# A change to a kernel

A Trainium2 kernel in raw Bass. Each change is traced through the code before it is run; then its result is given, and at the end why.

## The inputs

From the reference program:

~~~python
kernel_name = 'mk_lm_tower_d2_tok_ids256_r4_c89d5e'
~~~

The reference program's inputs, by name, type and shape:

~~~text
x: int32 [128, 128]
L0_tok_embed_table: float32 [25000, 150]
L0_tok_W1: float32 [75, 64]
L0_tok_b1: float32 [64]
L0_tok_W2: float32 [75, 64]
L0_tok_b2: float32 [64]
L0_tok_Wa: float32 [64, 1]
L0_tok_ba: float32 [1]
L0_attn_Wq: float32 [64, 64]
L0_attn_bq: float32 [64]
L0_attn_Wk: float32 [64, 64]
L0_attn_bk: float32 [64]
L0_attn_Wv: float32 [64, 64]
L0_attn_bv: float32 [64]
L0_attn_Wo: float32 [64, 64]
L0_attn_bo: float32 [64]
L0_ffn_ln1_w: float32 [64]
L0_ffn_ln2_w: float32 [64]
L0_ffn_wq: float32 [64, 64]
L0_ffn_wk: float32 [32, 64]
L0_ffn_wv: float32 [32, 64]
L0_ffn_wo: float32 [64, 64]
L0_ffn_router_w: float32 [8, 64]
L0_ffn_w1: float32 [8, 170, 64]
L0_ffn_w2: float32 [8, 64, 170]
L0_ffn_w3: float32 [8, 170, 64]
L1_attn_conv_w: float32 [64, 64, 5]
L1_attn_conv_b: float32 [64]
L1_attn_sqrt_beta: float32 [1, 1, 64]
L1_attn_ln_w: float32 [64]
L1_attn_ln_b: float32 [64]
L1_attn_q_w: float32 [64, 64]
L1_attn_q_b: float32 [64]
L1_attn_k_w: float32 [64, 64]
L1_attn_k_b: float32 [64]
L1_attn_v_w: float32 [64, 64]
L1_attn_v_b: float32 [64]
L1_attn_out_w: float32 [64, 64]
L1_attn_out_b: float32 [64]
L1_attn_gammas: float32 [8, 1, 1]
L1_ffn_attention_mask: float32 [8, 1, 1, 1024]
L1_ffn_wr: float32 [64, 1]
L1_ffn_br: float32 [1]
L1_ffn_w1: float32 [64, 256]
L1_ffn_b1: float32 [256]
L1_ffn_w2: float32 [256, 64]
L1_ffn_b2: float32 [64]
~~~

## The kernel

This version passes the check below. Parts that the changes do not touch are left out, as marked.

~~~python
from contextlib import ExitStack
import concourse.bass as bass
import numpy as np
from concourse import mybir
ALU = mybir.AluOpType
ACT = mybir.ActivationFunctionType
AX = mybir.AxisListType.X
F32 = mybir.dt.float32
BF16 = mybir.dt.bfloat16
I32 = mybir.dt.int32
P = 128
D = 64
GB = 4
W = GB * P
# ... lines 15 to 41 left out
def grouped(ap, width):
    return ap.rearrange("p (g w) -> p g w", w=width)
def over(ap, width):
    return ap[:, :, None].to_broadcast([ap.shape[0], ap.shape[1], width])
class Mem:
# ... lines 47 to 50 left out
    def ps(self, name, shape, dt=F32):
        return self.ctx.enter_context(self.nc.psum_tensor(name, shape, dt))
# ... lines 53 to 66 left out
def phase_embed_attend(nc, dram, H, ident, gathered, NB):
# ... lines 68 to 70 left out
    NG = NB // GB
    SLOTS = 4
# ... lines 73 to 76 left out
    with ExitStack() as ctx:
# ... lines 78 to 80 left out
        nothing = m.sb("nothing", [P, 2], I32)
# ... lines 82 to 104 left out
        mx = [m.sb(f"mx{u}", [P, GB]) for u in range(SLOTS)]
# ... lines 106 to 119 left out
        S = Signals(m, "a", SLOTS,
                    gpsimd="idx_staged settled bias_added",
                    tensor="rows0_turned rows1_turned projected x_turned y_made v_made scored p_turned attended",
                    scalar="rows0_kept gate_exp0 gate_exp log_var rstd_made xT_kept v_kept p_exp pT_kept",
                    vector="rows1_kept gate_plus gated part0 part1 h0_made stats moments centred yT_kept "
                           "max_made shifted live_made live_row inv_sum inv_live att_made h_made")
# ... lines 126 to 140 left out
        with nc.Block() as block:
# ... lines 142 to 180 left out
            def _(pe):
# ... lines 182 to 194 left out
                def body(unit):
# ... lines 196 to 232 left out
                    if on:
# ... lines 234 to 241 left out
                        done.then_inc(S["v_made"], 1)
                    on, n, u = unit(SCORE)
                    if on:
                        pe.wait_ge(S["yT_kept"], S.now(n))
                        pe.wait_ge(S["shifted"], S.before(n))
# ... lines 247 to 249 left out
                        done.then_inc(S["scored"], 1)
# ... lines 251 to 260 left out
            def _(act):
# ... lines 262 to 265 left out
                nc.scalar.activation(tokw[:, :, D], b_rows[0:KE, 0:2], ACT.Copy).then_inc(folded_sb, 1)
                nc.scalar.activation(qk[:], b_x[0:KX, 0:KX], ACT.Copy, scale=D ** -0.5)\
                    .then_inc(folded_sb, 1)
                nc.scalar.activation(vo[:, 0:D], b_y[0:KX, 0:D], ACT.Copy).then_inc(folded_sb, 1)
                nc.scalar.activation(nba[:], nba[:], ACT.Copy, scale=-1.0).then_inc(folded_sb, 1)
                act.wait_ge(folded_sb, 4)
                act.wait_ge(preset, 2 * SLOTS + 3)
                def body(unit):
                    on, n, u = unit(EXP)
                    if on:
                        act.wait_ge(S["shifted"], S.now(n))
                        nc.scalar.activation(pr[u][:], pr[u][:], ACT.Exp).then_inc(S["p_exp"], 1)
                    on, n, u = unit(CENTRE)
                    if on:
# ... lines 280 to 283 left out
                        nc.scalar.activation(rstd[u][:], rstd[u][:], ACT.Exp, scale=-0.5).then_inc(S["rstd_made"], 1)
                    on, n, u = unit(SCORE)
                    if on:
                        act.wait_ge(S["v_made"], S.now(n))
# ... lines 288 to 306 left out
                    if on:
                        act.wait_ge(S["p_turned"], S.now(n))
                        act.wait_ge(S["attended"], S.past(n))
                        nc.scalar.activation(pT[u][:], b_out[:], ACT.Copy).then_inc(S["pT_kept"], 1)
                    on, n, u = unit(TURN_X)
                    if on:
                        act.wait_ge(S["x_turned"], S.now(n))
                        act.wait_ge(S["scored"], S.past(n))
                        nc.scalar.activation(xT[u][0:D, :], b_x[0:D, :], ACT.Copy).then_inc(S["xT_kept"], 1)
                pipeline(act, body)
            @block.vector
            def _(dve):
# ... lines 319 to 326 left out
                def body(unit):
# ... lines 328 to 337 left out
                    if on:
                        dve.wait_ge(S["y_made"], S.now(n))
                        dve.wait_ge(S["scored"], S.past(n))
# ... lines 341 to 346 left out
                    if on7:
                        dve.wait_ge(S["scored"], S.now(n7))
                        nc.vector.tensor_reduce(mx[u7][:], grouped(b_s[:], P), AX, ALU.max).then_inc(S["max_made"], 1)
# ... lines 350 to 356 left out
                    if on7:
                        dve.wait_ge(S["max_made"], S.now(n7))
                        dve.wait_ge(S["p_turned"], S.past(n7))
                        nc.vector.tensor_tensor(grouped(pr[u7][:], P), grouped(b_s[:], P), over(mx[u7][:], P),
                                                ALU.subtract).then_inc(S["shifted"], 1)
# ... lines 362 to 406 left out
def phase_block_attention(nc, dram, H, rows, logits, sent, ident, NB):
    NH, HD, NKV = 4, 16, 2
    NE = dram["router"].shape[1]
    STRIP = P // NH
    NG = NB // GB
    NQ = 2 * NG
    HALF = W // 2
    KEPT = 6
    PT = 8
    with ExitStack() as ctx:
        m_ = Mem(nc, ctx)
# ... lines 418 to 437 left out
        mx = [m_.sb(f"b_mx{u}", [P, 2, GB]) for u in range(2)]
# ... lines 439 to 447 left out
        bS = m_.ps("b_S", [P, 2, 512])
# ... lines 449 to 454 left out
        U = {name: m_.sem(f"b_{name}") for name in
             ("scored", "max_made", "shifted", "exped", "turned", "pT_kept")}
        G = {name: m_.sem(f"bg_{name}") for name in
             ("summed", "mean_made", "centred", "squared", "spread", "log_var", "rstd_made", "x_made", "rstd_sq",
              "msq_made", "log_msq", "rms_made", "xn_made", "x_turned", "xT_kept", "q_made", "q_kept", "k0_made",
              "k0_kept", "k1_made", "k1_kept", "k_made", "v_made", "v_kept", "attended", "attT_kept", "back",
              "inv_sum", "y_made", "y_turned", "yT_kept", "out_made", "x2_made", "h_made", "squared2", "spread2",
              "log_ss", "rms2_made", "flat_half", "flat_made", "flat_turned", "flT_kept", "routed",
# ... lines 463 to 465 left out
        def there(n):
            return 0 <= n < NG
        def after(eng, name, n):
            if n >= 0:
                eng.wait_ge(G[name], min(n, NG - 1) + 1)
# ... lines 471 to 478 left out
        with nc.Block() as block:
# ... lines 480 to 493 left out
            def _(pool):
                pool.wait_ge(ready, READY)
                for K in range(FIRST, LAST + 1):
                    m, j = K // 2, K % 2
                    if j == 0:
                        n = m + 3
                        if there(n):
# ... lines 501 to 503 left out
                            pool.tensor_tensor(hc[n % 2][:], H[:, n * GB:(n + 1) * GB, :], over(mean[:], D),
                                               ALU.subtract).then_inc(G["centred"], 1)
# ... lines 506 to 537 left out
            def _(pe):
                pe.wait_ge(ready, READY)
                def scores(K):
                    m, j = K // 2, K % 2
                    s = m % 2
                    if j == 0:
                        pe.wait_ge(G["q_kept"], m + 1)
                        pe.wait_ge(G["k_made"], m + 1)
                    if K >= 1:
                        pe.wait_ge(U["shifted"], K)
                    for e in range(2):
                        nc.tensor.matmul(bS[:, e, :], ident_b[:], hide[:, None, :].to_broadcast([P, GB, P]),
                                         start=True, stop=False)
                    for b in range(GB):
                        half, c = place(b)
                        c = slice(half * HALF + c.start, half * HALF + c.stop)
                        for e in range(2):
                            r = slice(STRIP * (2 * j + e), STRIP * (2 * j + e + 1))
                            last = nc.tensor.matmul(bS[:, e, cols(b)], q[s][r, c], k0[s][r, c], start=False,
                                                    stop=(b == GB - 1))
                    last.then_inc(U["scored"], 1)
                def turn(K, e):
                    w = 2 * K + e
                    pe.wait_ge(U["exped"], K + 1)
# ... lines 562 to 674 left out
            def _(act):
                act.preload_act_table_set("natural_log_exp_and_others")
                act.wait_ge(ready, READY)
                def keep(K, e):
# ... lines 679 to 682 left out
                    nc.scalar.activation(pT[w % PT][:], bT[:], ACT.Copy).then_inc(U["pT_kept"], 1)
                for K in range(FIRST, LAST + 1):
                    m, j = K // 2, K % 2
                    if j == 0:
# ... lines 687 to 694 left out
                        if there(n):
                            act.wait_ge(G["y_turned"], n + 1)
                            after(act, "out_made", n - 1)
                            nc.scalar.activation(yT[:], XB[:, 0, 0:HALF], ACT.Copy).then_inc(G["yT_kept"], 1)
# ... lines 699 to 706 left out
                    else:
                        n = m - 1
                        if there(n):
                            act.wait_ge(G["attended"], n + 1)
                            after(act, "back", n - 1)
                            nc.scalar.activation(attT[:], bO[:], ACT.Copy).then_inc(G["attT_kept"], 1)
                        n = m + 2
                        if there(n):
                            act.wait_ge(G["x_turned"], n + 1)
                            after(act, "v_made", n - 2)
                            nc.scalar.activation(xT[n % 2][:], XA[:, 0, 0:HALF], ACT.Copy).then_inc(G["xT_kept"], 1)
# ... lines 718 to 720 left out
                        if there(n):
                            act.wait_ge(G["flat_turned"], n + 1)
                            after(act, "routed", n - 1)
                            nc.scalar.activation(flT[:], XB[:, 0, :], ACT.Copy).then_inc(G["flT_kept"], 1)
                        n = m + 1
                        if there(n):
                            act.wait_ge(G["v_made"], n + 1)
# ... lines 728 to 734 left out
                    if 0 <= K < NQ:
                        act.wait_ge(U["shifted"], K + 1)
                        nc.scalar.activation(pr[K % 2][:], pr[K % 2][:], ACT.Exp).then_inc(U["exped"], 1)
                    if j == 0:
                        n = m + 3
                        if there(n):
# ... lines 741 to 746 left out
                            nc.scalar.activation(rstd[:], rstd[:], ACT.Exp, scale=-0.5).then_inc(G["rstd_made"], 1)
                        n = m - 3
                        if there(n):
# ... lines 750 to 753 left out
                            nc.scalar.activation(ss2[:], ss2[:], ACT.Exp, scale=-0.5).then_inc(G["rms2_made"], 1)
                    else:
# ... lines 756 to 761 left out
                        if there(n):
# ... lines 763 to 766 left out
                            nc.scalar.activation(rms[:], rms[:], ACT.Exp, scale=-0.5).then_inc(G["rms_made"], 1)
            @block.vector
            def _(dve):
# ... lines 770 to 788 left out
                for K in range(FIRST, LAST + 1):
                    m, j = K // 2, K % 2
                    if j == 0:
# ... lines 792 to 802 left out
                        if there(n):
                            if n >= 2:
                                dve.wait_ge(U["scored"], 2 * (n - 1))
                            rope(n, q[n % 2], XB, rope_q, "q_made", "q_kept")
                    else:
                        n = m + 1
                        if there(n):
                            if n >= 2:
                                dve.wait_ge(U["scored"], 2 * (n - 1))
# ... lines 812 to 814 left out
                    if 0 <= K < NQ:
                        u = K % 2
                        dve.wait_ge(U["scored"], K + 1)
                        nc.vector.tensor_reduce(mx[u][:].rearrange("p e b -> p (e b)"),
                                                bS[:].rearrange("p e (b t) -> p (e b) t", t=P), AX, ALU.max)\
                            .then_inc(U["max_made"], 1)
                        dve.wait_ge(U["max_made"], K + 1)
                        if K >= 2:
                            dve.wait_ge(U["turned"], 2 * (K - 1))
                        nc.vector.tensor_tensor(pr[u][:].rearrange("p e (b t) -> p (e b) t", t=P),
                                                bS[:].rearrange("p e (b t) -> p (e b) t", t=P),
                                                over(mx[u][:].rearrange("p e b -> p (e b)"), P), ALU.subtract)\
                            .then_inc(U["shifted"], 1)
                    if j == 0:
                        n = m + 3
                        if there(n):
                            dve.wait_ge(G["squared"], n + 1)
                            after(dve, "msq_made", n - 1)
                            nc.vector.tensor_reduce(ss[:], sq[:], AX, ALU.add).then_inc(G["spread"], 1)
                        n = m - 3
                        if there(n):
                            dve.wait_ge(G["squared2"], n + 1)
                            after(dve, "flat_made", n - 1)
                            nc.vector.tensor_reduce(ss2[:], sq2[:], AX, ALU.add).then_inc(G["spread2"], 1)
# ... lines 839 to 861 left out
def phase_experts(nc, dram, rows, logits, slot, sent, back_rows, ident, NB):
    NE = dram["router"].shape[1]
# ... lines 864 to 866 left out
    HALF = P // 2
# ... lines 868 to 871 left out
    with ExitStack() as ctx:
        m = Mem(nc, ctx)
        ln2, rank = m.sb("e_ln2", [P, 1]), m.sb("rank", [P, NE])
        earlier, ones = m.sb("e_earlier", [P, P]), m.sb("e_ones", [P, P])
        tile_start, place = m.sb("e_tile_start", [P, NT]), m.sb("e_place", [P, 1])
        ex, tie, pick, both, first = [m.sb(f"e_{name}", [P, NB, NE]) for name in ("ex", "tie", "pick", "both", "first")]
# ... lines 878 to 897 left out
        shifted, exped, counted, summed = [m.sem(f"e_{name}") for name in ("shifted", "exped", "counted", "summed")]
# ... lines 899 to 910 left out
        def there(i):
            return 0 <= i < NT
        with nc.Block() as block:
# ... lines 914 to 1028 left out
            def _(act):
                act.preload_act_table_set("natural_log_exp_and_others")
                act.wait_ge(shifted, 1)
                nc.scalar.activation(ex[:], ex[:], ACT.Exp).then_inc(exped, 1)
# ... lines 1033 to 1041 left out
                for i in range(NT + 1):
# ... lines 1043 to 1053 left out
                    if there(i - 1):
# ... lines 1055 to 1057 left out
                        nc.scalar.activation(yT[(i - 1) % 2][:], bY[:, 0:TILE], ACT.Copy).then_inc(yT_kept, 1)
            @block.vector
            def _(dve):
# ... lines 1061 to 1068 left out
                nc.vector.tensor_tensor(ex[:], logits[:], over(top[:], NE), ALU.subtract).then_inc(shifted, 1)
# ... lines 1070 to 1095 left out
                dve.wait_ge(exped, 1)
# ... lines 1097 to 1103 left out
                step(nc.vector.tensor_tensor(ex[:], ex[:], tie[:], ALU.subtract))
                step(nc.vector.tensor_reduce(rows[:, :, 2 * D], tie[:], AX, ALU.add))
                step(nc.vector.tensor_reduce(rows[:, :, 2 * D + 1], ex[:], AX, ALU.add))
# ... lines 1107 to 1110 left out
                step(nc.vector.tensor_scalar(padded[:], over_r[:], WHOLE, float(TILE), ALU.subtract, ALU.mult))
                step(nc.vector.tensor_tensor_scan(ends[:], ones[:, 0:NP], padded[:], 0.0, ALU.mult, ALU.add))
                step(nc.vector.tensor_tensor(offset[:], ends[:], padded[:], ALU.subtract))
# ... lines 1114 to 1116 left out
                step(nc.vector.tensor_reduce(slot_f[:], upto[:].rearrange("p q b -> p b q"), AX, ALU.add))
# ... lines 1118 to 1120 left out
                step(nc.vector.tensor_reduce(pair_f[:], past, AX, ALU.add))
# ... lines 1122 to 1147 left out
def phase_decay_attention(nc, dram, H, slot, back_rows, ident, NB):
    HD, NH = 8, 8
# ... lines 1150 to 1153 left out
    HALF = P // 2
    SEG = 3 * P
    NG = NB // GB
    PAIRS = NH // 2
    NQ = NG * PAIRS
    KEEP_V, KEEP_P, KEEP_T, KEEP_M = 3, 3, 8, 2
    KEEP_Q, KEEP_D, KEEP_S = 3, 3, 3
    with ExitStack() as ctx:
        m_ = Mem(nc, ctx)
# ... lines 1163 to 1173 left out
        pos, posg = m_.sb("d_pos", [P, SEG]), m_.sb("d_posg", [P, NH, SEG])
        cont = m_.sb("d_cont", [P, 2 * SEG])
        hide_f, hide = m_.sb("d_hide_f", [P, SEG]), m_.sb("d_hide", [P, SEG], BF16)
# ... lines 1177 to 1184 left out
        hT, hTr = m_.sb("d_hT", [P, 2 * P]), m_.sb("d_hTr", [P, SEG])
# ... lines 1186 to 1188 left out
        mx, mx2 = [[m_.sb(f"d_{name}{u}", [P, 2, 2, 2]) for u in range(2)] for name in ("mx", "mx2")]
        rtot = [m_.sb(f"d_rtot{u}", [P, 2, 2, 2]) for u in range(2)]
        ex = [m_.sb(f"d_ex{u}", [P, 2, SEG]) for u in range(2)]
        decay = [m_.sb(f"d_decay{u}", [P, 2, SEG]) for u in range(KEEP_D)]
        later = [m_.sb(f"d_later{u}", [P, 1 + 2 * SEG]) for u in range(2)]
        p2 = [m_.sb(f"d_p2{u}", [P, 2, SEG]) for u in range(KEEP_P)]
        sc = [m_.sb(f"d_sc{u}", [P, 2, SEG]) for u in range(KEEP_S)]
# ... lines 1196 to 1202 stand in the diff
        fetched = [m_.sem(f"d_fetched{u}") for u in range(KEEP_M)]
        U = {name: m_.sem(f"d_{name}") for name in
             ("scored", "copied", "max_made", "shifted", "exped", "scanned", "inv_total", "placed", "scaled", "log_done",
              "root_done", "decay_made", "weighed", "max2_made", "shifted2", "turned", "pT_kept")}
        Q = {name: m_.sem(f"dq_{name}") for name in ("near_done", "attended", "attT_kept", "back", "inv_sum", "y_made")}
        G = {name: m_.sem(f"dg_{name}") for name in
             ("joined", "summed", "mean_made", "centred", "squared", "spread", "log_var", "rstd_made", "xn_made", "biased",
              "zb_made", "squared2", "spread2", "log_var2", "rstd2_made", "hn_made", "x_turned", "h_turned", "xT_kept",
              "hT_kept", "hTr_kept", "filtered", "q_made", "q_kept", "k_made", "k_kept", "v_made", "v_kept", "y_turned",
# ... lines 1212 to 1214 left out
        FIRST, LAST = -24, NQ + 8
        def there(n):
            return 0 <= n < NG
        def step_there(K):
            return 0 <= K < NQ
        def quad_there(i):
            return 0 <= i < NQ // 2
        def after(eng, name, n):
            if n >= 0:
                eng.wait_ge(G[name], min(n, NG - 1) + 1)
        def long(tile):
            return tile[:, :, 0:2 * P].rearrange("p e (g t) -> p e g t", t=P)
        def short(tile):
            return tile[:, :, 2 * P:SEG].rearrange("p e (g t) -> p e g t", t=HALF)
        def wide(small, which, width):
            return small[:, which][:, :, :, None].to_broadcast([P, 2, 2, width])
        with nc.Block() as block:
# ... lines 1232 to 1239 left out
            def _(pool):
                pool.wait_ge(ready, READY)
                for K in range(FIRST, LAST + 1):
                    m, j = K // PAIRS, K % PAIRS
                    if step_there(K - 1):
                        u, d, h = (K - 1) % 2, (K - 1) % KEEP_D, 2 * ((K - 1) % PAIRS)
                        pool.wait_ge(U["scanned"], K)
                        if K - 1 >= KEEP_D:
                            pool.wait_ge(U["weighed"], K - KEEP_D)
                        pool.tensor_tensor(decay[d][:], later[u][:, 0:2 * SEG].rearrange("p (e s) -> p e s", e=2),
# ... lines 1250 to 1252 left out
                        pool.tensor_tensor(long(decay[d]), long(decay[d]), wide(rtot[u], 1, P), ALU.mult)
                        pool.tensor_tensor(short(decay[d]), short(decay[d]), wide(rtot[u], 0, HALF), ALU.mult)\
# ... lines 1255 to 1262 left out
                    if step_there(K - 2):
                        u, w = (K - 2) % 2, (K - 2) % KEEP_P
                        pool.wait_ge(U["max2_made"], 2 * (K - 1))
                        pool.tensor_tensor(long(p2[w]), long(p2[w]), wide(mx2[u], 1, P), ALU.subtract)
                        pool.tensor_tensor(short(p2[w]), short(p2[w]), wide(mx2[u], 0, HALF), ALU.subtract)\
                            .then_inc(U["shifted2"], 1)
                    n = m + 5
                    if j == 2 and there(n):
                        pool.wait_ge(fetched[n % KEEP_M], 16 * GB * (n // KEEP_M + 1))
# ... lines 1272 to 1284 stand in the diff
                            after(pool, "squared", n - 1)
                            pool.tensor_scalar(mean[:], mean[:], 1.0 / D, None, ALU.mult).then_inc(G["mean_made"], 1)
                            pool.wait_ge(G["mean_made"], n + 1)
                            pool.tensor_tensor(hc[:], H[:, n * GB:(n + 1) * GB, :], over(mean[:], D), ALU.subtract)\
                                .then_inc(G["centred"], 1)
# ... lines 1290 to 1308 left out
            def _(pe):
                pe.wait_ge(loaded, 16 * LOADS)
                nc.tensor.matmul(X0[0:3, :], lnb[:], wqk[:], start=True, stop=True)
# ... lines 1312 to 1315 left out
                def scores(K, bank):
                    m, j = K // PAIRS, K % PAIRS
                    s, c = m % KEEP_Q, j // 2
                    for e in range(2):
                        nc.tensor.matmul(bank[:, e, 0:SEG], ident_b[:], hide[:], start=True, stop=False)
                    for g, S in ((0, 1), (1, 1), (0, 0), (1, 0)):
                        cols = slice(g * P, (g + 1) * P) if S else slice(2 * P + g * HALF, 2 * P + (g + 1) * HALF)
                        keys = slice(g * P + (0 if S else HALF), (g + 1) * P)
                        for e in range(2):
                            r = slice(STRIP * (j % 2 * 2 + e), STRIP * (j % 2 * 2 + e) + 2 * HD)
                            last = nc.tensor.matmul(bank[:, e, cols],
                                                    qT[s][r, c, (2 * g + S) * P:(2 * g + S + 1) * P],
                                                    kT[s][r, c, keys], start=False, stop=(g == 1 and S == 0))
                    return last
                def turn(K, e):
# ... lines 1331 to 1336 left out
                    for t in range(3):
                        last = nc.tensor.transpose(bT[:, t * P:(t + 1) * P], p2[K % KEEP_P][:, e, t * P:(t + 1) * P],
                                                   ident[:])
                    last.then_inc(U["turned"], 1)
                def values(i):
# ... lines 1342 to 1347 left out
                    def weigh_values(g, S):
                        rows = slice(0, P) if S else slice(g * HALF, (g + 1) * HALF)
                        for side in range(2):
                            b = 2 * g + side
                            at = (g * P if S else 2 * P) + side * HALF
                            for e in range(QUAD):
                                last = nc.tensor.matmul(bO[e * STRIP:(e + 1) * STRIP,
                                                           b * P + S * HALF:b * P + (S + 1) * HALF],
                                                        vs[rows, b if S else GB + side, QUAD * c + e, :],
                                                        pT[(QUAD * i + e) % KEEP_T][rows, at:at + HALF],
# ... lines 1358 to 1371 left out
                        cols = slice((2 * which + c) * P, (2 * which + c + 1) * P)
                        out = bank[:, c * 2 * P:(c + 1) * 2 * P]
                        nc.tensor.matmul(out, bias[:, cols], ones[:], start=(c == 0), stop=False)
                        last = nc.tensor.matmul(out, wqk[:, cols], rows, start=False, stop=(c == 1))
                    return last
# ... lines 1377 to 1390 stand in the diff
                        turn(K - 3, 0)
                    if j == 0 and there(m + 2):
                        pe.wait_ge(G["xT_kept"], m + 3)
                        after(pe, "h_made", m - 3)
                        after(pe, "k_kept", m)
# ... lines 1396 to 1400 left out
                    if j == 2:
                        if there(m + 1):
                            pe.wait_ge(G["q_kept"], 2 * (m + 2))
                            pe.wait_ge(G["hTr_kept"], m + 2)
                            for g in range(2):
                                nc.tensor.matmul(X0[:, g * P:(g + 1) * P], hTr[:, g * P:(g + 1) * P], wv[:],
                                                 start=True, stop=True)
                            nc.tensor.matmul(X0[:, 2 * P:SEG], hTr[:, 2 * P:SEG], wv[:], start=True, stop=True)\
                                .then_inc(G["v_made"], 1)
                        if there(m - 2):
                            pe.wait_ge(Q["y_made"], 2 * (m - 1))
                            after(pe, "k_kept", m + 1)
                            after(pe, "h_made", m - 3)
                            turn_pairs(X1, 0, y[(m - 2) % 2], "y_turned")
                    if j == 3 and there(m - 2):
                        pe.wait_ge(G["yT_kept"], m - 1)
                        for g in range(2):
# ... lines 1418 to 1427 stand in the diff
                        pe.wait_ge(G["hTr_kept"], m + 2)
                        after(pe, "zb_made", m + 2)
                        after(pe, "h_made", m - 3)
                        project(X1, 1, hTr[:, 0:2 * P]).then_inc(G["k_made"], 1)
                    if j == 3:
                        if there(m + 3):
                            pe.wait_ge(G["xn_made"], m + 4)
                            after(pe, "v_kept", m + 1)
                            turn_pairs(X0, 0, xn, "x_turned")
                        if there(m + 2):
                            pe.wait_ge(G["hn_made"], m + 3)
                            after(pe, "v_kept", m + 1)
                            turn_pairs(X0, 2 * P, hn, "h_turned")
                    if K % 2 and quad_there(i):
                        pe.wait_ge(Q["attT_kept"], i + 1)
                        if step_there(K - 3):
# ... lines 1444 to 1451 left out
            def _(act):
# ... lines 1453 to 1455 left out
                nc.scalar.activation(gab[:], gab[:], ACT.Exp, scale=-1.0).then_inc(softened, 1)
# ... lines 1457 to 1459 left out
                def keep_turned(K, e):
# ... lines 1461 to 1464 left out
                    nc.scalar.activation(pT[w % KEEP_T][:], bT[:, 0:SEG], ACT.Exp).then_inc(U["pT_kept"], 1)
                def reciprocal_deviation(out, spread, eps, n, log_done, made):
                    nc.scalar.activation(out[:], spread[:], ACT.Ln, scale=1.0 / D, bias=eps).then_inc(G[log_done], 1)
                    act.wait_ge(G[log_done], n + 1)
                    nc.scalar.activation(out[:], out[:], ACT.Exp, scale=-0.5).then_inc(G[made], 1)
# ... lines 1470 to 1480 stand in the diff
                        n = m + 3
                        if there(n):
                            act.wait_ge(G["centred"], n + 1)
                            after(act, "spread", n - 1)
                            nc.scalar.activation(sq[:], hc[:], ACT.Square).then_inc(G["squared"], 1)
                        n = m + 2
                        if there(n):
                            act.wait_ge(G["zb_made"], n + 1)
                            after(act, "spread2", n - 1)
# ... lines 1490 to 1510 stand in the diff
                            act.wait_ge(G["q_made"], n + 1)
                            if n >= KEEP_Q:
                                act.wait_ge(U["scored"], PAIRS * (n - KEEP_Q + 1))
                            for side in range(2):
                                out = grouped(qT[n % KEEP_Q][:].rearrange("p c x -> p (c x)"), P)
                                nc.scalar.activation(out[:, :, side * HALF:(side + 1) * HALF], grouped(X0[:], HALF),
                                                     ACT.Copy, scale=half[:, side:side + 1]).then_inc(G["q_kept"], 1)
                    if j == 1:
                        n = m + 1
                        if there(n):
                            act.wait_ge(G["k_made"], n + 1)
                            if n >= KEEP_Q:
                                act.wait_ge(U["scored"], PAIRS * (n - KEEP_Q + 1))
                            nc.scalar.activation(kT[n % KEEP_Q][:].rearrange("p c x -> p (c x)"), X1[:], ACT.Copy)\
                                .then_inc(G["k_kept"], 1)
# ... lines 1526 to 1535 left out
                    if j == 2:
                        n = m + 1
                        if there(n):
                            act.wait_ge(G["v_made"], n + 1)
                            if n >= KEEP_V:
                                act.wait_ge(Q["attended"], 2 * (n - KEEP_V + 1))
                            nc.scalar.activation(v[n % KEEP_V][:].rearrange("p b h e -> p (b h) e")[:, :, 0:HD],
                                                 grouped(X0[:, 0:SEG], HD), ACT.Copy).then_inc(G["v_kept"], 1)
                        n = m - 2
                        if there(n):
                            act.wait_ge(G["y_turned"], n + 1)
                            after(act, "out_made", n - 1)
                            nc.scalar.activation(yT[:], X1[:, 0:2 * P], ACT.Copy).then_inc(G["yT_kept"], 1)
                    if j == 3:
                        n = m + 3
                        if there(n):
                            act.wait_ge(G["x_turned"], n + 1)
                            if there(n - 1):
                                act.wait_ge(G["h_turned"], n)
                            after(act, "filtered", n - 1)
                            nc.scalar.activation(xT[:, :, PADT:], grouped(X0[:, 0:2 * P], P), ACT.Copy)\
                                .then_inc(G["xT_kept"], 1)
                        n = m + 2
# ... lines 1559 to 1566 stand in the diff
                steps = [0]
                def link(ins):
                    steps[0] += 1
                    ins.then_inc(chain, 1)
                    dve.wait_ge(chain, steps[0])
# ... lines 1572 to 1581 left out
                taps = grouped(conv[:].rearrange("p t o -> p (t o)"), D)
                link(nc.vector.tensor_reduce(tapsum[:], taps, AX, ALU.add))
                nc.vector.scalar_tensor_tensor(taps, over(tapsum[:], D), -1.0 / D, taps, ALU.mult, ALU.add)\
                    .then_inc(ready, 1)
                link(nc.vector.tensor_reduce(biassum[:], convb[:], AX, ALU.add))
# ... lines 1587 to 1589 left out
                link(nc.vector.tensor_tensor(bqk[:], X0[0:3, :], bqk[:], ALU.add))
                link(nc.vector.tensor_scalar(bqk[:, 0:2 * P], bqk[:, 0:2 * P], HD ** -0.5, None, ALU.mult))
                link(nc.vector.tensor_copy(bqk_h[:], bqk[:]))
                link(nc.vector.tensor_tensor(bqk_rest[:], bqk[:], bqk_h[:], ALU.subtract))
                link(nc.vector.tensor_copy(bqk_m[:], bqk_rest[:]))
                link(nc.vector.tensor_tensor(bqk_l[:], bqk_rest[:], bqk_m[:], ALU.subtract))
# ... lines 1596 to 1611 left out
                nc.vector.tensor_tensor(posg[:], pos[:, None, :].to_broadcast([P, NH, SEG]), over(gam[:], SEG), ALU.mult)\
# ... lines 1613 to 1627 left out
                dve.wait_ge(ready, READY)
                for K in range(FIRST, LAST + 1):
                    m, j = K // PAIRS, K % PAIRS
                    if step_there(K):
                        u = K % 2
# ... lines 1633 to 1655 stand in the diff
                            dve.wait_ge(U["shifted2"], K - 3)
                        nc.vector.tensor_reduce(mx2[u][:, 1], long(p2[w]), AX, ALU.max).then_inc(U["max2_made"], 1)
                        nc.vector.tensor_reduce(mx2[u][:, 0], short(p2[w]), AX, ALU.max).then_inc(U["max2_made"], 1)
                    if j == 1:
                        n = m + 3
                        if there(n):
                            dve.wait_ge(G["squared"], n + 1)
                            after(dve, "log_var", n - 1)
                            nc.vector.tensor_reduce(ss[:], sq[:], AX, ALU.add).then_inc(G["spread"], 1)
                        n = m + 2
                        if there(n):
                            dve.wait_ge(G["squared2"], n + 1)
                            after(dve, "log_var2", n - 1)
                            nc.vector.tensor_reduce(ss2[:], sq2[:], AX, ALU.add).then_inc(G["spread2"], 1)
                    if step_there(K):
                        u = K % 2
                        dve.wait_ge(U["exped"], K + 1)
# ... lines 1673 to 1679 stand in the diff
                            dve.wait_ge(U["scaled"], K - 1)
                        sums = later[u][:, 1:1 + 2 * SEG].rearrange("p (e s) -> p e s", e=2)
                        nc.vector.reciprocal(rtot[u][:, 1], long(sums)[:, :, :, P - 1]).then_inc(U["inv_total"], 1)
                        nc.vector.reciprocal(rtot[u][:, 0], short(sums)[:, :, :, HALF - 1]).then_inc(U["inv_total"], 1)
                    i = (K - 5) // 2
# ... lines 1685 to 1696 left out
                    if j == 0:
                        n = m + 2
                        if there(n):
                            dve.wait_ge(G["filtered"], n + 1)
                            after(dve, "hn_made", n - 1)
                            nc.vector.tensor_tensor(zb[:], grouped(X1[:, 0:2 * P], D),
                                                    convb[:, None, :].to_broadcast([P, GB, D]), ALU.add)\
                                .then_inc(G["zb_made"], 1)
                    if j == 3:
                        n = m - 2
                        if there(n):
# ... lines 1708 to 1710 left out
                            nc.vector.tensor_tensor(hs, grouped(X1[:, 0:2 * P], D), hs, ALU.add).then_inc(G["h_made"], 1)
                        n = m + 4
                        if there(n):
                            dve.wait_ge(G["joined"], n + 1)
                            after(dve, "centred", n - 1)
                            nc.vector.tensor_reduce(mean[:], H[:, n * GB:(n + 1) * GB, :], AX, ALU.add)\
                                .then_inc(G["summed"], 1)
        m_.clear_semaphores()
def phase_selected_mlp(nc, dram, out, H, ident, NB):
# ... lines 1720 to 1722 left out
    NG = NB // GB
    FULL = 16
    NF = NB // FULL
    PAIRS = GB // 2
    AHEAD = 2
    with ExitStack() as ctx:
# ... lines 1729 to 1732 left out
        X = m.sb("g_X", [P, NB, D])
# ... lines 1734 to 1738 left out
        xT = [m.sb(f"g_xT{u}", [P, PAIRS * P]) for u in range(2)]
        hid = [m.sb(f"g_hid{u}", [P, NC, 2, PAIRS * P]) for u in range(2)]
# ... lines 1741 to 1745 left out
        bA = [m.ps(f"g_A{u}", [P, 512]) for u in range(2)]
        bB = [m.ps(f"g_B{u}", [P, 512]) for u in range(2)]
        bH = [m.ps(f"g_H{u}", [P, 2, 512]) for u in range(2)]
# ... lines 1749 to 1752 left out
        weighed, shifted = m.sem("g_weighed"), m.sem("g_shifted")
# ... lines 1754 to 1770 left out
        with nc.Block() as block:
# ... lines 1772 to 1787 left out
            def _(pool):
                pool.wait_ge(loaded, 16 * LOADS)
                for n in range(NG):
# ... lines 1791 to 1795 left out
                    if n >= 2:
                        pool.wait_ge(weighed, n - 1)
# ... lines 1798 to 1805 left out
            def _(pe):
# ... lines 1807 to 1836 left out
                for n in range(NG):
                    if n == SELECT - 1:
                        pe.wait_ge(shifted, 1)
# ... lines 1840 to 1855 left out
            def _(act):
                act.preload_act_table_set("natural_log_exp_and_others")
                for k in range(NF):
# ... lines 1859 to 1863 left out
                    if k >= 1:
# ... lines 1865 to 1869 left out
                        nc.scalar.activation(rstd[:, back], rstd[:, back], ACT.Exp, scale=-0.5).then_inc(rstd_made, 1)
# ... lines 1871 to 1875 left out
                nc.scalar.activation(rstd[:, back], rstd[:, back], ACT.Exp, scale=-0.5).then_inc(rstd_made, 1)
                act.preload_act_table_set("gelu_apprx_tanh_and_others")
                act.wait_ge(loaded, 16 * LOADS)
                def keep(n):
# ... lines 1880 to 1882 left out
                    nc.scalar.activation(xT[n % 2][:], bA[n % 2][:, 0:PAIRS * P], ACT.Copy).then_inc(xT_kept, 1)
# ... lines 1884 to 1894 left out
            def _(dve):
# ... lines 1896 to 1901 left out
                for k in range(NF):
                    cols = slice(k * FULL, (k + 1) * FULL)
                    nc.vector.tensor_reduce(sums[:, cols], full(H, k), AX, ALU.add).then_inc(summed, 1)
# ... lines 1905 to 1910 left out
                def weigh(n):
                    dve.wait_ge(weighted, n + 1)
                    nc.vector.tensor_reduce(weight[:, n * GB:(n + 1) * GB], xw[n % 2][:], AX, ALU.add)\
                        .then_inc(weighed, 1)
# ... lines 1915 to 1923 left out
                def choose(n):
                    nth = top8[:, (TOPK - 1) % 8:(TOPK - 1) % 8 + 1]
                    if n == REDUCED:
                        dve.wait_ge(weighed, NG)
                        nc.vector.tensor_scalar(weight[:], weight[:], br[:, 0:1], None, ALU.add).then_inc(shifted, 1)
# ... lines 1929 to 1969 left out
def tower(nc, dram, out, NB):
    NE = dram["router"].shape[1]
# ... lines 1972 to 1995 left out
def lay_out(inputs):
# ... lines 1997 to 2033 left out
    NE, HID = g["L0_ffn_w1"].shape[:2]
# ... lines 2035 to 2037 left out
    for k, both in enumerate(pairs):
# ... lines 2039 to 2056 left out
        both = np.zeros((P, P), np.float32)
# ... lines 2058 to 2061 left out
        both = np.zeros((2, D, 2, 4, 4, 8), np.float32)
# ... lines 2063 to 2098 left out
def kernel(**inputs):
# ... lines 2100 to 2103 left out
    NB = laid["tokens"].shape[1]
# ... lines 2105 to 2112 left out
~~~

## The check

Each version is built for the chip and then run in the instruction-level simulator with its race detector on. The run must end, and the outputs must be finite and agree with the reference within bounds. A version can fail by a data race, a semaphore race, a deadlock, NaN or inf, wrong values, a read of memory that it has not written, or a refusal by the build. The simulator fills memory that was never written with NaN and refuses most reads of bytes that still belong to an earlier tile.

## Change 1, to the kernel above

~~~diff
--- before.py
+++ after.py
@@ -1196,7 +1196,8 @@
         pT = [m_.sb(f"d_pT{u}", [P, SEG]) for u in range(KEEP_T)]
         attT, inv = m_.sb("d_attT", [P, W]), m_.sb("d_inv", [P, GB, QUAD])
         y, yT = [m_.sb(f"d_y{u}", [P, GB, D]) for u in range(2)], m_.sb("d_yT", [P, 2 * P])
-        bS = [m_.ps(f"d_S{u}", [P, 2, 512]) for u in range(2)]
+        bS, bE = m_.ps("d_S", [P, 2, 512]), m_.ps("d_E", [P, 1024])
+        inner = bE[:, 0:2 * SEG]
         bT, bO, X0, X1 = [m_.ps(f"d_{name}", [P, 512]) for name in ("T", "O", "X0", "X1")]
         loaded, ready, chain = m_.sem("d_loaded"), m_.sem("d_ready"), m_.sem("d_chain")
         folded, softened, carried = m_.sem("d_folded"), m_.sem("d_softened"), m_.sem("d_carried")
@@ -1272,13 +1273,6 @@
                         hs = H[:, n * GB:(n + 1) * GB, :]
                         pool.tensor_tensor(hs, hs, moe[n % KEEP_M][:], ALU.add).then_inc(G["joined"], 1)
                     if j == 0:
-                        n = m + 1
-                        if there(n):
-                            pool.wait_ge(G["hT_kept"], n + 1)
-                            after(pool, "v_made", n - 1)
-                            pool.tensor_copy(grouped(hTr[:, 0:2 * P], P), grouped(hT[:], P)[:, :, ::-1])
-                            pool.tensor_copy(grouped(hTr[:, 2 * P:SEG], HALF), grouped(hT[:], P)[:, :, HALF - 1::-1])\
-                                .then_inc(G["hTr_kept"], 1)
                         n = m + 3
                         if there(n):
                             pool.wait_ge(G["summed"], n + 1)
@@ -1377,14 +1371,6 @@
                 for K in range(FIRST, LAST + 1):
                     m, j = K // PAIRS, K % PAIRS
                     i = (K - 5) // 2
-                    if step_there(K + 1):
-                        if (K + 1) % PAIRS == 0:
-                            pe.wait_ge(G["q_kept"], 2 * ((K + 1) // PAIRS + 1))
-                            pe.wait_ge(G["k_kept"], (K + 1) // PAIRS + 1)
-                        if K >= 1:
-                            pe.wait_ge(U["shifted"], 2 * K)
-                            pe.wait_ge(U["copied"], K)
-                        scores(K + 1, bS[(K + 1) % 2]).then_inc(U["scored"], 1)
                     if K % 2 and quad_there(i):
                         values(i)
                     if step_there(K - 3):
@@ -1418,10 +1404,19 @@
                             last = nc.tensor.matmul(X1[:, g * P:(g + 1) * P], yT[:, g * P:(g + 1) * P], wout[:],
                                                     start=True, stop=True)
                         last.then_inc(G["out_made"], 1)
+                    if step_there(K + 1):
+                        if (K + 1) % PAIRS == 0:
+                            pe.wait_ge(G["q_kept"], 2 * ((K + 1) // PAIRS + 1))
+                            pe.wait_ge(G["k_kept"], (K + 1) // PAIRS + 1)
+                        if K >= 0:
+                            pe.wait_ge(U["copied"], K + 1)
+                            pe.wait_ge(U["shifted"], 2 * (K + 1))
+                        scores(K + 1, bS).then_inc(U["scored"], 1)
                     if step_there(K - 3):
                         turn(K - 3, 1)
                     if j == 0 and there(m + 1):
                         pe.wait_ge(G["hT_kept"], m + 2)
+                        pe.wait_ge(G["hTr_kept"], m + 2)
                         after(pe, "v_kept", m)
                         project(X0, 0, hT[:]).then_inc(G["q_made"], 1)
                     if j == 1 and there(m + 1):
@@ -1470,11 +1465,21 @@
                 for K in range(FIRST, LAST + 1):
                     m, j = K // PAIRS, K % PAIRS
                     i = (K - 5) // 2
+                    if step_there(K - 2):
+                        act.wait_ge(U["root_done"], K - 1)
+                        act.wait_ge(U["scanned"], min(K, NQ))
+                        nc.scalar.activation(inner, decay[(K - 2) % KEEP_D][:].rearrange("p e s -> p (e s)"), ACT.Exp,
+                                             scale=-1.0).then_inc(U["decay_made"], 1)
                     if K % 2 and quad_there(i):
                         act.wait_ge(Q["attended"], i + 1)
                         if i >= 1:
                             act.wait_ge(Q["back"], i)
                         nc.scalar.activation(attT[:], bO[:], ACT.Copy).then_inc(Q["attT_kept"], 1)
+                    if step_there(K):
+                        if K >= KEEP_S:
+                            act.wait_ge(U["weighed"], K - KEEP_S + 1)
+                        act.wait_ge(U["scored"], K + 1)
+                        nc.scalar.activation(sc[K % KEEP_S][:], bS[:, :, 0:SEG], ACT.Copy).then_inc(U["copied"], 1)
                     if step_there(K - 3):
                         keep_turned(K - 3, 0)
                     if j == 1:
@@ -1490,21 +1495,17 @@
                             nc.scalar.activation(sq2[:], zb[:], ACT.Square).then_inc(G["squared2"], 1)
                     if step_there(K):
                         act.wait_ge(U["shifted"], 2 * (K + 1))
-                        nc.scalar.activation(ex[K % 2][:], ex[K % 2][:], ACT.Exp).then_inc(U["exped"], 1)
+                        if K >= 2:
+                            act.wait_ge(U["weighed"], K - 1)
+                        nc.scalar.activation(inner, ex[K % 2][:].rearrange("p e s -> p (e s)"), ACT.Exp).then_inc(U["exped"], 1)
                     if step_there(K - 3):
                         keep_turned(K - 3, 1)
-                    if step_there(K):
-                        if K >= KEEP_S:
-                            act.wait_ge(U["weighed"], K - KEEP_S + 1)
-                        nc.scalar.activation(sc[K % KEEP_S][:], bS[K % 2][:, :, 0:SEG], ACT.Copy).then_inc(U["copied"], 1)
                     if step_there(K - 1):
                         u = (K - 1) % KEEP_D
                         act.wait_ge(U["scaled"], K)
                         nc.scalar.activation(decay[u][:], decay[u][:], ACT.Ln, bias=1e-18).then_inc(U["log_done"], 1)
                         act.wait_ge(U["log_done"], K)
                         nc.scalar.activation(decay[u][:], decay[u][:], ACT.Exp, scale=0.5).then_inc(U["root_done"], 1)
-                        act.wait_ge(U["root_done"], K)
-                        nc.scalar.activation(decay[u][:], decay[u][:], ACT.Exp, scale=-1.0).then_inc(U["decay_made"], 1)
                     if j == 0:
                         n = m + 1
                         if there(n):
@@ -1559,8 +1560,11 @@
                         if there(n):
                             act.wait_ge(G["h_turned"], n + 1)
                             after(act, "q_made", n - 1)
-                            after(act, "hTr_kept", n - 1)
                             nc.scalar.activation(hT[:], X0[:, 2 * P:4 * P], ACT.Copy).then_inc(G["hT_kept"], 1)
+                            after(act, "v_made", n - 1)
+                            nc.scalar.activation(grouped(hTr[:, 0:2 * P], P), grouped(X0[:, 2 * P:4 * P], P)[:, :, ::-1], ACT.Copy)
+                            nc.scalar.activation(grouped(hTr[:, 2 * P:SEG], HALF), grouped(X0[:, 2 * P:4 * P], P)[:, :, HALF - 1::-1],
+                                                 ACT.Copy).then_inc(G["hTr_kept"], 1)
             @block.vector
             def _(dve):
                 dve.wait_ge(loaded, 16 * LOADS)
@@ -1633,23 +1637,21 @@
                         dve.wait_ge(U["scored"], K + 1)
                         if K >= 2:
                             dve.wait_ge(U["exped"], K - 1)
-                        nc.vector.tensor_reduce(mx[u][:, 1], long(bS[u]), AX, ALU.max).then_inc(U["max_made"], 1)
-                        nc.vector.tensor_reduce(mx[u][:, 0], short(bS[u]), AX, ALU.max).then_inc(U["max_made"], 1)
+                        nc.vector.tensor_reduce(mx[u][:, 1], long(bS), AX, ALU.max).then_inc(U["max_made"], 1)
+                        nc.vector.tensor_reduce(mx[u][:, 0], short(bS), AX, ALU.max).then_inc(U["max_made"], 1)
                         dve.wait_ge(U["max_made"], 2 * K + 1)
-                        if K >= 2:
-                            dve.wait_ge(U["scanned"], K - 1)
-                        nc.vector.tensor_tensor(long(ex[u]), long(bS[u]), wide(mx[u], 1, P), ALU.subtract)\
+                        nc.vector.tensor_tensor(long(ex[u]), long(bS), wide(mx[u], 1, P), ALU.subtract)\
                             .then_inc(U["shifted"], 1)
                         dve.wait_ge(U["max_made"], 2 * K + 2)
-                        nc.vector.tensor_tensor(short(ex[u]), short(bS[u]), wide(mx[u], 0, HALF), ALU.subtract)\
+                        nc.vector.tensor_tensor(short(ex[u]), short(bS), wide(mx[u], 0, HALF), ALU.subtract)\
                             .then_inc(U["shifted"], 1)
                     if step_there(K - 2):
-                        u, w, d = K % 2, (K - 2) % KEEP_P, (K - 2) % KEEP_D
+                        u, w = K % 2, (K - 2) % KEEP_P
                         dve.wait_ge(U["copied"], K - 1)
                         dve.wait_ge(U["decay_made"], K - 1)
                         if K - 2 >= KEEP_P:
                             dve.wait_ge(U["turned"], 2 * (K - 1 - KEEP_P))
-                        nc.vector.scalar_tensor_tensor(p2[w][:], decay[d][:], 1e-5, sc[(K - 2) % KEEP_S][:],
+                        nc.vector.scalar_tensor_tensor(p2[w][:], inner.rearrange("p (e s) -> p e s", e=2), 1e-5, sc[(K - 2) % KEEP_S][:],
                                                        ALU.max, ALU.mult).then_inc(U["weighed"], 1)
                         dve.wait_ge(U["weighed"], K - 1)
                         if K - 2 >= 2:
@@ -1673,7 +1675,7 @@
                         if K >= 2:
                             dve.wait_ge(U["placed"], K - 1)
                         nc.vector.tensor_tensor_scan(later[u][:, 1:1 + 2 * SEG], cont[:],
-                                                     ex[u][:].rearrange("p e s -> p (e s)"), 0.0, ALU.mult, ALU.add)\
+                                                     inner, 0.0, ALU.mult, ALU.add)\
                             .then_inc(U["scanned"], 1)
                         dve.wait_ge(U["scanned"], K + 1)
                         if K >= 2:
~~~

### Trace

1. Hunks, in order.
 - PSUM: `bS` goes from two [P,2,512] tiles to one (2 banks). `bE` [P,1024] is new (2 banks), and `inner = bE[:, 0:768]`.
 - Pool: the two `hTr` copies and their waits on `hT_kept` and `v_made` go.
 - PE: `scores(K + 1)` moves later in the iteration, uses the single `bS`, and waits `copied` K+1 and `shifted` 2(K+1). The q project gains `hTr_kept`.
 - ACT: `decay_made` moves to iteration K for index K-2 and writes `inner`. The `sc` copy moves ahead of the exp and waits `scored`. The exp writes `inner` and waits `weighed` K-1. The `hTr` copies now read X0.
 - DVE: it reads the single `bS`, drops the `scanned` wait before `ex`, and takes weigh and scan inputs from `inner`.

2. Space and operands. PSUM was 4 + 4 banks and is now 2 + 2 + 4 = 8, so it fits. `inner` is fp32, 768 columns, over two banks of one tile. ACT may write it and DVE may read it. The weigh takes `inner` from PSUM and `sc` from SBUF, which is one PSUM tensor, within the limit. The scan takes `cont` from SBUF and `inner` from PSUM, also one. The Pool reads `decay`, `later` and `rtot`, all in SBUF, and never `inner`. This closes.

3. Does anything read `inner` before it is written? The scan at K=0 waits `exped` 1, which ACT posts after writing all 768 columns. The weigh of index 0 at K=2 waits `decay_made` 1. Both readers are covered.

4. `hTr` on ACT. For group n=m+2 at j=3, ACT waits `h_turned` n+1, then `after(act, "v_made", n - 1)`, which needs `v_made` ≥ n. PE posted that at j=2 of the same m, and `k_made` precedes it in PE order, so old `hTr` readers are finished. At n=0 there is no wait and no old reader. The last group, NG-1, comes at m=NG-3, and its project at m=NG-2 waits `hTr_kept` NG. X0 is overwritten by the q project only after `hTr_kept` m+2, the new line. ACT is strict FIFO, so the increment on the second copy follows the first. The slices [:, :, ::-1] and [:, :, HALF-1::-1] have 128 and 64 elements, matching their outputs. This holds.

5. The dropped `scanned` wait before writing `ex[u]`. The scan no longer reads `ex`; only the ACT exp does. DVE waits `exped` K-1 at K≥2, meaning index K-2 has been read. At K=2 that is `exped` 1, the exp of `ex[0]`. The removed line guarded a reader that no longer exists.

6. Could the new order hang?
 - At K=0, PE posted `scored` 1 in iteration -1. ACT copies (`copied` 1), DVE shifts (`shifted` 2), and PE issues scores(1). ACT writes exp 0, and DVE scans to `scanned` 1.
 - At K=2, ACT first waits `root_done` 1 (its own, iteration 1) and `scanned` 2 (DVE iteration 1), then posts `decay_made` 1. It copies to `copied` 3. DVE shifts to 6 and weighs index 0 (`weighed` 1). ACT's exp wants `weighed` 1 and proceeds. DVE scans to 3.
 - A middle trip, K=6, repeats this with `scanned` 6, `decay_made` 5, `weighed` 5. PE's earlier `turn(K - 3, 0)` needs work from iteration 5 only, and ACT's copy stands ahead of `keep_turned`.
 The printed lines show no cycle.

7. `inner` reuse in the steady state. Exp K is written after `weighed` K-1, so the weigh of index K-2 has finished reading. Decay K-2 is written after `scanned` K, so scan K-1 has finished. Each alternate write is ordered behind its reader by one of these two waits, while both exist.

8. `inner` reuse at the tail. Is the write of decay NQ-1 ordered behind the read of decay NQ-2?
 - At K=NQ, ACT writes decay NQ-2 into `inner` after `scanned` NQ. `step_there(NQ)` is false, so the whole exp block is skipped, together with `act.wait_ge(U["weighed"], K - 1)`.
 - At K=NQ+1, ACT waits `root_done` NQ (its own) and `scanned` min(NQ+1, NQ) = NQ, already met, then writes `inner` again.
 - DVE reads decay NQ-2 at its iteration NQ, after its last scan in iteration NQ-1, so `scanned` NQ says nothing about that read.

9. Other waits that might order step 8. In iteration NQ, ACT waits `scaled` NQ. The Pool posts it from `scanned` NQ, and its printed `weighed` wait is only K - KEEP_D = NQ-3. `keep_turned(NQ-3, ...)` rests on `turned` for index NQ-3, hence on `max2_made` of NQ-3, which DVE makes in iteration NQ-1. None reaches `weighed` NQ-1, and the group branches at m=NG are for groups that do not exist or for old ones. The write over `inner` stays unordered with the DVE read of the same bytes. In time the read probably ends first, behind ACT's Ln and Exp, but no semaphore says so.

10. `bS` sharing. Is the ACT copy ordered against DVE's reads? The earlier copy stood behind `act.wait_ge(U["shifted"], 2 * (K + 1))`, after DVE's last read. The new one waits `scored` K+1 and no longer `shifted`, and DVE's reduce waits that same `scored` value. At K=0 both start at `scored` 1 on the same two banks, all partitions, and again every step. The Trainium skill (PSUM) states that ScalarE and VectorE reads of one bank and quadrant at once raise `PSUM_COLLISION`, read against read included. This is a bank conflict from the first step.

11. PE's next write of `bS` is sound: `copied` K+1 and `shifted` 2(K+1) cover both readers. `sc[K % 3]` is reused after `weighed` K-2, which covers index K-3. `decay[d]` is rewritten by the Pool after `weighed`, which follows `decay_made`, so ACT's later read is covered.

12. Weighing. The values and shapes hold and no hang was found. Two unordered accesses remain: the ACT and DVE reads of `bS` in every step, met first, and the tail overwrite of `inner`, which no printed wait closes. Whether a detector counts read against read is less certain than the second, a plain write after read. Both point to the same kind of failure, so the forecast is a data race or bank conflict.

Verdict before the run: it fails with a data race (chance of passing: 12 in 100).

### Result

The version failed with a data race.

~~~text
PsumBankConflict: PSUM bank conflict (core 0): Activation READ(d_S) and the earlier DVE READ(d_S) both use PSUM bank 0, partitions 0-31, and nothing orders them: the earlier instruction is DVE instruction #1756 and engine Activation is only synchronized with DVE instructions through #1751.
Prior Instruction I-29847 : DVE TensorTensor wait:S[d_max_made]>=2 out=[dt.float32@d_ex0_set+256:[[768, 128], [384, 2], [1, 128]]] in=[dt.float32@d_S_set+256:[[1024, 128], [512, 2], [1, 128]], dt.float32@d_mx0_set:[[8, 128], [1, 4], [0, 64]]] op=AluOpType.subtract  update:S[d_shifted]++1
Current Instruction I-25956 : ACT Activation wait:S[d_scored]>=1 out=[dt.float32@d_sc0_set:[[768, 128], [1, 768]]] in=[dt.float32@d_S_set:[[1024, 128], [512, 2], [1, 384]], 0, 1, 0] func=ActivationFunctionType.Copy  update:S[d_copied]++1
~~~

## Trying a fix

Step 10 found this: ACT's copy of `d_S` into `d_sc0` waits only `d_scored` >= 1, while DVE #1756 subtracts from `d_S` and ACT is synchronized through #1751. The copy needs `shifted` 2(K+1). Steps 8 and 9 add the tail: `decay` NQ-1 needs `weighed` NQ-1 before its write.

~~~diff
--- before.py
+++ after.py
@@ -1469,4 +1469,6 @@
                         act.wait_ge(U["root_done"], K - 1)
                         act.wait_ge(U["scanned"], min(K, NQ))
+                        if K > NQ:
+                            act.wait_ge(U["weighed"], K - 2)
                         nc.scalar.activation(inner, decay[(K - 2) % KEEP_D][:].rearrange("p e s -> p (e s)"), ACT.Exp,
                                              scale=-1.0).then_inc(U["decay_made"], 1)
@@ -1480,4 +1482,5 @@
                             act.wait_ge(U["weighed"], K - KEEP_S + 1)
                         act.wait_ge(U["scored"], K + 1)
+                        act.wait_ge(U["shifted"], 2 * (K + 1))
                         nc.scalar.activation(sc[K % KEEP_S][:], bS[:, :, 0:SEG], ACT.Copy).then_inc(U["copied"], 1)
                     if step_there(K - 3):
~~~

`shifted` 2(K+1) follows DVE's last read of `bS`, and the next DVE read stands behind `scored`, which PE posts after `copied`. DVE's shift needs only `scored` K+1 and `exped` K-1, both from earlier iterations, so no cycle arises. At NQ+1 the wait is `weighed` NQ-1, fed by `decay_made` NQ-1 of the iteration before. The remaining risk lies in left-out lines and in the moved `hTr` copies. Chance of passing: 84 in 100.

The patched version passed the check.

The run confirms that with both waits the check meets no fault; neither hunk ran alone, so the tail wait is not proven needed, and the patched version was not run on a chip. The patch cures the fault. It gives up the overlap of ACT's copy with DVE's reads of `bS`. Making DVE wait for `copied` before its reduce is another place. "DVE's shift needs only" is false: it also waits for its own `max_made`.

## Why change 1 failed

The deciding rule, stated by the Trainium skill (PSUM) and enforced by the message, is that two engines may not use one bank and quadrant unordered, reads included. Before the change the copy followed the `shifted` wait. At the tail, a shared buffer's next write must follow its last read. Before, each decay exponential stayed in its `decay` slot and each score exponential in its `ex` slot.

A chip would be harmed too where the reads overlap, which is likely because both start on one count: colliding readers mostly get wrong data.

The trace in hindsight. The forecast was right; step 10 decided it, with K=0 and the `d_S` banks. Step 12 doubted without need whether read against read counts: the reported pair is READ against READ, and the skill page cited in step 10 counts such a pair on the chip. Steps 8 and 9 named a second fault, the overwrite of `inner` at K=NQ+1. The patched version closes it with the `weighed` K-2 wait under `if K > NQ`, the weigh of index NQ-2. The failing run stopped before that point, so no run showed that fault. Steps 6 and 9 rest partly on left-out lines.

To carry over. When a PSUM access is moved ahead of a wait, check whether that wait also kept it apart from another engine's accesses to the same bank and quadrant, since even read against read counts. When a buffer is shared by alternating writers, check the tail iterations where one writer's guarded block is skipped together with its wait.
